# A change to a kernel

A Trainium2 kernel in raw Bass. Each change is traced through the code before it is run; then its result is given, and at the end why.

## The inputs

From the reference program:

~~~python
kernel_name = 'mk_perceiver_d1_seqx_r2_ac9f15'
~~~

The reference program's inputs, by name, type and shape:

~~~text
x: float32 [1, 256, 2048]
ctx_4096: float32 [1, 25088, 2048]
L0_attn_Wq: float32 [2048, 64, 32]
L0_attn_bq: float32 [64, 32]
L0_attn_Wk: float32 [2048, 64, 8]
L0_attn_bk: float32 [64, 8]
L0_attn_Wv: float32 [2048, 64, 8]
L0_attn_bv: float32 [64, 8]
L0_ffn_W_base: float32 [2048, 2048]
L0_ffn_b_base: float32 [2048]
L0_ffn_W_gate: float32 [8, 2048]
L0_ffn_A: float32 [8, 16, 2048]
L0_ffn_B: float32 [8, 2048, 16]
~~~

## The kernel

This version passes the check below. Parts that the changes do not touch are left out, as marked.

~~~python
from contextlib import ExitStack
import concourse.bass as bass
from concourse import mybir
F32 = mybir.dt.float32
U32 = mybir.dt.uint32
ALU = mybir.AluOpType
ACT = mybir.ActivationFunctionType
AX = mybir.AxisListType
F32R = mybir.dt.float32r
BF16 = mybir.dt.bfloat16
P = 128
BANK = 512
LN_EPS = 1e-5
# ... lines 14 to 19 stand in the diff
OUT_BANK = 6
def perceiver_block(nc, x, ctx, wq, bq, wk, bk, wv, bv, w_base, b_base, w_gate, lora_a, lora_b, out):
    _, TOK, DIM = x.shape
    KEYS = ctx.shape[1]
    DH, HEADS = bq.shape
    KVH = bk.shape[1]
    REP = HEADS // KVH
    EXPERTS, RANK, _ = lora_a.shape
    OUTF = w_base.shape[0]
    TT = TOK // P
    DC = DIM // P
    KB = 512
    KT = KB // P
    NB = KEYS // KB
    PIECES = 4
# ... lines 35 to 38 left out
    FB = OUTF // KB
    OCT = P // 8
    SQ = 32
    QR = P // SQ
    QF = DIM // QR
    RG = KB // SQ
    HALF = QF // 2
    CH = DC // 2
    RING_CH = 4
    RING_TR = 4
    LEAD = 3
    AHEAD = 3
    assert TT == 2 and QKC == BANK and ER == P and NB * KB == KEYS and NB % 2 == 1 and DIM == PIECES * BANK
    X_GROUPS = TT * DC // 4
    G_X0 = 0
    G_PT = G_X0 + X_GROUPS
    G_X1 = G_PT + TT * NB
    G_A = G_X1 + X_GROUPS
# ... lines 57 to 60 left out
    X_START = (G_X0, G_X1)
# ... lines 62 to 66 left out
    PC = QKC // P
# ... lines 68 to 81 left out
    with ExitStack() as stack:
        def sem(name):
            return stack.enter_context(nc.semaphore(name))
# ... lines 85 to 90 left out
        def put(at, name, shape, dt=F32):
            return nc.alloc_sbuf_tensor_at(name, shape, dt, offset=at)
        def sb(name, shape, dt=F32):
            size = 4
            for n in shape[1:]:
                size *= n
            return put(room(size), name, shape, dt)
        KIB = 1024
        at_raw = room(16 * KIB)
        at_quart = room(32 * KIB)
        at_hi = room(32 * KIB)
        at_lo = room(32 * KIB)
        at_chunk = room(16 * KIB)
# ... lines 104 to 109 stand in the diff
        tr = put(at_tr, "tr", [P, RING_TR, KB])
        ch_hi = put(at_chunk, "ch_hi", [P, RING_CH, KB], F32R)
        ch_lo = put(at_chunk + 8 * KIB, "ch_lo", [P, RING_CH, KB], F32R)
        probs = put(at_probs, "probs", [P, TT, KB])
        pt_hi = put(at_probs + 4 * KIB, "pt_hi", [P, TT, KT, P], F32R)
        pt_lo = put(at_probs + 8 * KIB, "pt_lo", [P, TT, KT, P], F32R)
        wq_in = put(at_probs + 12 * KIB, "wq_in", [P, DIM])
        wq_out = put(at_probs + 20 * KIB, "wq_out", [P, QKC])
        win = put(at_probs + 12 * KIB, "win", [P, P // SQ, DIM // QR])
        stage = put(at_probs + 20 * KIB, "stage", [P, 4 * P])
        stage2 = put(at_probs + 12 * KIB, "stage2", [P, 4 * P])
        stages = (stage, sb("stage_b", [P, 4 * P]))
        at_b = room(8 * KIB)
        b_nat = put(at_b, "b_nat", [P, DC, ER])
        x1_sum = put(at_b, "x1_sum", [P, TT, QKC])
        scrap = put(at_b + 4 * KIB, "scrap", [P, TT, QKC])
        at_acc = room(16 * KIB)
        acc = put(at_acc, "acc", [P, TT, DIM])
        more_hi = put(at_acc, "more_hi", [P, RING_CH, KB], F32R)
        more_lo = put(at_acc + 8 * KIB, "more_lo", [P, RING_CH, KB], F32R)
        xt_hi = sb("xt_hi", [P, DC, TOK], F32R)
# ... lines 131 to 136 stand in the diff
        x_nat = put(at_quart, "x_nat", [P, TT, DIM])
        side_rows = put(at_quart + 16 * KIB, "side_rows", [P, DIM])
        w_rows = (put(at_quart + 24 * KIB, "w_rows0", [P, KT, BANK]), put(at_probs + 12 * KIB, "w_rows1", [P, KT, BANK]),
                  put(at_raw, "w_rows2", [P, KT, BANK]), put(at_raw + 8 * KIB, "w_rows3", [P, KT, BANK]))
        a_nat = put(at_quart + 24 * KIB, "a_nat", [P, DIM])
        k_nat = put(at_probs, "k_nat", [P, TT, 3, QKC], BF16)
        q_nat = put(at_quart, "q_nat", [P, TT, 3, QKC], BF16)
        qk_rest = put(at_quart + 6 * KIB, "qk_rest", [P, TT, QKC])
# ... lines 145 to 155 left out
        v_dup = put(at_lo, "v_dup", [P, TT, KVH, 2, DH])
        att_t = put(at_lo, "att_t", [P, 4, 4, P])
        scrap2 = put(at_lo, "scrap2", [P, TT, QKC])
        o_norm = put(at_lo + 8 * KIB, "o_norm", [P, KVH, P])
        b_t = put(at_lo + 12 * KIB, "b_t", [P, OUTF])
        b_base_all = put(at_lo + 20 * KIB, "b_base_all", [P, OUTF])
# ... lines 162 to 169 left out
        neg_max = sb("neg_max", [P, 2, TT])
        blk_max = sb("blk_max", [P, TT])
        alpha = sb("alpha", [P, 2, TT])
        row_sum = sb("row_sum", [P, TT])
        denom = sb("denom", [P, TT])
        denom_s = sb("denom_s", [P, TT])
        stats = sb("stats", [P, TT, 4, 6])
        mean_var = sb("mean_var", [P, TT, 2])
        var_eps = sb("var_eps", [P, TT])
        std = sb("std", [P, TT])
        ln_a = sb("ln_a", [P, TT])
        ln_b = sb("ln_b", [P, TT])
        late_at = [at_lo + 28 * KIB]
        late_end = at_lo + 32 * KIB
        def late(name, shape, dt=F32):
# ... lines 185 to 191 left out
        att_max = late("att_max", [P, 2, 8])
        att_rs = late("att_rs", [P, 2, 32])
        gate_m = late("gate_m", [P, TT])
        gate_e = late("gate_e", [P, TT, EXPERTS])
        gate_s = late("gate_s", [P, TT])
        gate_r = late("gate_r", [P, TT])
        gate_p = late("gate_p", [P, TT, EXPERTS])
        top8 = late("top8", [P, TT, 8])
        top_i = late("top_i", [P, TT, 8], U32)
        top_f = late("top_f", [P, TT, 2])
        top_s = late("top_s", [P, TT])
        top_w = late("top_w", [P, TT, 2])
        pick = late("pick", [P, TT, 2, EXPERTS])
        route = late("route", [P, TT, EXPERTS])
        hw = late("hw", [P, TT, ER])
        hw_t = late("hw_t", [P, TT, P])
        late_at = [at_probs + KIB * 4]
        late_end = at_probs + KIB * 8
        o_sum = late("o_sum", [P, TT, 2])
        o_mean = late("o_mean", [P, TT])
        mean4 = late("mean4", [P, TT])
        cross = late("cross", [P, TT])
        square = late("square", [P, TT])
        shift = late("shift", [P, TT])
        var3 = late("var3", [P, TT])
        lg = late("lg", [P, TT, EXPERTS])
        ln3_a = late("ln3_a", [P, TT])
        ln3_b = late("ln3_b", [P, TT])
        warm = late("warm", [P, 4])
        ps = stack.enter_context(nc.psum_tensor("ps", [P, 8, BANK], F32))
        qk_dram = nc.dram_tensor("qk_dram", (2, 3, KVH, TOK, DH), BF16)
        wq_dram = nc.dram_tensor("wq_dram", (DIM, QKC), F32)
        wt_dram = nc.dram_tensor("wt_dram", (DC, P, OUTF), F32)
        wp_dram = nc.dram_tensor("wp_dram", (PC, P, OUTF), F32)
# ... lines 226 to 231 stand in the diff
        wq_loaded = sem("wq_loaded")
        wq_half = sem("wq_half")
        wq_summed = sem("wq_summed")
        wq_stored = sem("wq_stored")
        group_done = sem("group_done")
        hi_drained = sem("hi_drained")
        lo_drained = sem("lo_drained")
        plain_done = sem("plain_done")
        plain_drained = sem("plain_drained")
        nat_hi_ready = sem("nat_hi_ready")
        nat_ready = [sem(f"nat_ready{j}") for j in range(PIECES)]
        chunk_transposed = sem("chunk_transposed")
# ... lines 244 to 249 left out
        xhat_ready = sem("xhat_ready")
# ... lines 251 to 257 left out
        out_ready = sem("out_ready")
# ... lines 259 to 308 left out
        wk_rows = wk.rearrange("(a c i) d h -> a i c (d h)", a=QR, i=SQ)
        wv_rows = wv.rearrange("(a c i) d h -> a i c (d h)", a=QR, i=SQ)
        wq_rows = wq_dram.rearrange("(a c i) n -> a i c n", a=QR, i=SQ)
# ... lines 312 to 315 left out
        class Turn:
            def __init__(self, i, step, off=0):
                self.i, self.step, self.off, self.parity = i, step, off, (1 + step) % 2
                self.first = isinstance(i, int) and i < 0
                self.last = isinstance(i, int) and 2 * i + 1 + step == NB - 1
                self.over = isinstance(i, int) and 2 * i + 1 + step == NB
                self.second = isinstance(i, int) and 2 * i + 1 + step == 1
            def times(self, n, plus=0):
# ... lines 324 to 329 stand in the diff
            return SCORE_BANK + v - PIECES if by_tiles and v >= PIECES else OUT_BANK + v % 2
        FIRST = Turn(-1, 1)
        START = (Turn(0, 0), Turn(0, 1))
        PAIRS = (NB - 3) // 2
        WQ_PAIRS = DC // 2
        LAST_M = PAIRS - WQ_PAIRS
        assert LAST_M == OUTF // P - 1
        REST = (Turn(PAIRS, 0), Turn(PAIRS, 1))
# ... lines 338 to 343 left out
        def in_w_pairs(eng, work):
            with eng.Fori(0, PAIRS - WQ_PAIRS) as m:
                for step in range(2):
                    work(Turn(m, step, WQ_PAIRS), m)
        block = stack.enter_context(nc.Block())
        @block.sync
        def _(sp):
            def load_rows(j, src):
# ... lines 352 to 360 stand in the diff
            def load_in_chunks(to, src, a, done):
                sp.dma_start(to.rearrange("p (c a i) -> p a c i", a=QR, i=SQ)[:, a],
                             src[:, a * QF:(a + 1) * QF].rearrange("p (c i) -> p c i", i=SQ)).then_inc(done, 16)
            def load_win(m):
                for a in range(QR):
                    sp.dma_start(win[a * SQ:(a + 1) * SQ],
                                 w_base[bass.ds(m * P, P), a * QF:(a + 1) * QF].rearrange("(r j) x -> j r x", j=SQ)
                                 ).then_inc(win_loaded, 16)
            def store_turned(m, k):
                sp.wait_ge(win_turned, m * 5 + k + 1)
                if k < 4:
                    to, of = wt_dram[4 * k:4 * k + 4, :, bass.ds(m * P, P)], stages[k % 2]
                else:
                    to, of = wp_dram[:, :, bass.ds(m * P, P)], stage2
                sp.dma_start(to.rearrange("c p o -> p c o"), of[:].rearrange("p (c o) -> p c o", c=4)).then_inc(wt_stored[k], 16)
            for t in range(TT):
                for half in range(2):
# ... lines 378 to 386 stand in the diff
            def next_block(turn, m=None):
                step = turn.step if m is not None else None
                quarter = ctx_quarter
# ... lines 390 to 403 stand in the diff
                    sp.wait_ge(nat_ready[j], turn.times(1, 1))
                    load_rows(j + 2, ctx_rows(turn.times(KB), j + 2))
                    if j == 0 and step == 1:
                        store_turned(m, 4)
                if step == 0:
                    store_turned(m, 2)
                if step == 1:
# ... lines 411 to 422 stand in the diff
            sp.wait_ge(wq_stored, 16 * DC)
            load_win(0)
            in_w_pairs(sp, next_block)
            def load_expert(e):
                sp.dma_start(b_nat[:, :, e * RANK:(e + 1) * RANK],
                             lora_b[e].rearrange("(o p) r -> p o r", p=P)).then_inc(b_loaded, 16)
            next_block(REST[0], LAST_M)
            for e in range(EXPERTS // 2):
                load_expert(e)
            def load_w_rows(j, src):
                for a in range(QR):
                    sp.dma_start(w_rows[j][a * SQ:(a + 1) * SQ], src[a][:, 4 * j:4 * j + 4, :]).then_inc(w_rows_loaded[j], 16)
            last_row0 = REST[1].times(KB)
            sp.wait_ge(chunk_transposed, DC * (NB - 1) + CH)
            store_turned(LAST_M, 3)
            for j in range(2):
                sp.wait_ge(nat_ready[j + 2], NB - 1)
                load_rows(j, ctx_rows(last_row0, j))
# ... lines 441 to 443 left out
            sp.wait_ge(chunk_transposed, DC * NB)
# ... lines 445 to 448 left out
            sp.wait_ge(nat_ready[0], NB)
            load_rows(2, ctx_rows(last_row0, 2))
            store_turned(LAST_M, 4)
            sp.wait_ge(nat_ready[1], NB)
            load_rows(3, ctx_rows(last_row0, 3))
# ... lines 454 to 456 left out
            for j in range(2, PIECES):
                sp.wait_ge(nat_ready[j], NB)
# ... lines 459 to 461 left out
            for a in range(QR):
                load_in_chunks(side_rows[64:64 + EXPERTS, :], w_gate, a, gate_loaded)
            for n, rows in ((1, wq_rows), (2, wv_rows)):
                for j in range(PIECES):
                    sp.wait_ge(nat_ready[j], NB + n)
                    load_w_rows(j, rows)
# ... lines 468 to 472 left out
            def heads_back(w, to, parts):
                sp.wait_ge(qk_stored, TT * (2 - w) * 16)
                for k, part in enumerate(parts):
                    for t in range(TT):
                        at = P // TT * t + KVH * k
                        sp.dma_start(to[at:at + KVH], qk_dram[w, part, :, t * P:(t + 1) * P]).then_inc(qk_back, 16)
            store_qk(0, 1, k_nat)
            sp.wait_ge(nat_ready[0], NB + 3)
            for a in range(QR):
                load_in_chunks(a_nat[:], lora_a.rearrange("e r d -> (e r) d"), a, a_loaded)
            sp.wait_ge(nat_ready[1], NB + 3)
            heads_back(1, k_t, K_PARTS)
            store_qk(1, 0, q_nat)
            for j in range(2, PIECES):
                sp.wait_ge(nat_ready[j], NB + 3)
# ... lines 488 to 490 left out
            for i in range(FB * TT):
                ob, t = i // TT, i % TT
                sp.wait_ge(y_ready, i + 1)
                sp.dma_start(out_dram[:, t, ob * KB:(ob + 1) * KB], x2_b[:, t, ob * KB:(ob + 1) * KB]).then_inc(stored, 16)
            sp.wait_ge(stored, 16 * FB * TT)
        @block.gpsimd
        def _(pool):
            pool.memset(ident[:, :], 0.0).then_inc(consts_set, 1)
            pool.memset(ones[:, :], 1.0).then_inc(consts_set, 1)
            pool.iota(iota8[:, :], [[1, EXPERTS]], base=0, channel_multiplier=0,
                      allow_small_or_imprecise_dtypes=True).then_inc(consts_set, 1)
# ... lines 502 to 504 left out
            pool.wait_ge(consts_set, 3)
            pool.affine_select(out=ident[:, :], in_=ident[:, :], compare_op=ALU.not_equal, fill=1.0,
                               base=0, pattern=[[-1, P]], channel_multiplier=1).then_inc(consts, 1)
            for t in range(TT):
                pool.memset(acc[:, t, :], 0.0).then_inc(acc_updated, 1)
            def lo_piece(j, ready):
                pool.wait_ge(nat_hi_ready, ready)
                for t in range(KT):
                    last = pool.tensor_tensor(nat_lo[:, j, t], raw[:, j % 2, t], nat_hi[:, j, t].bitcast(F32), ALU.subtract)
                last.then_inc(nat_ready[j], 1)
            def split_block(turn, pieces=range(PIECES)):
# ... lines 516 to 521 stand in the diff
                    pool.dma_start(wq_in[:], wq[bass.ds(i * (2 * P) + step * P, P)].rearrange("p d h -> p (d h)")
                                   ).then_inc(wq_loaded, 16)
                    split_block(Turn(i, step), range(2))
                    pool.wait_ge(wq_loaded, i * 32 + 16 * step + 16)
                    pool.tensor_tensor(w4[:, :, 0], w4[:, :, 0], w4[:, :, 1], ALU.add).then_inc(wq_half, 1)
                    pool.tensor_tensor(w4[:, :, 2], w4[:, :, 2], w4[:, :, 3], ALU.add).then_inc(wq_half, 1)
                    pool.wait_ge(wq_half, i * 4 + 2 * step + 2)
                    pool.tensor_tensor(wq_out[:], w4[:, :, 0], w4[:, :, 2], ALU.add).then_inc(wq_summed, 1)
# ... lines 530 to 548 left out
            for j in range(PIECES - 1):
# ... lines 550 to 552 left out
                last.then_inc(nat_ready[j], 1)
            def load_base(w):
                if w < BASE_W:
                    of = wt_dram[w % DC, :, w // DC * KB:(w // DC + 1) * KB]
                else:
                    of = wp_dram[w % PC, :, (w - BASE_W) // PC * KB:((w - BASE_W) // PC + 1) * KB]
# ... lines 559 to 571 left out
            pool.wait_ge(xhat_ready, 2 * TT)
            pool.wait_ge(lo_drained, G_A)
            def sums(src, out, rows, before):
                quads = src[rows].rearrange("p (n j) -> p n j", j=REP)
                first, second = half_sum[0][rows], half_sum[1][rows]
                pool.tensor_tensor(first, quads[:, :, 0], quads[:, :, 1], ALU.add).then_inc(a_summed, 1)
                pool.tensor_tensor(second, quads[:, :, 2], quads[:, :, 3], ALU.add).then_inc(a_summed, 1)
                pool.wait_ge(a_summed, before + 2)
                for c in range(PC):
                    cols = slice(c * P, (c + 1) * P)
                    to = out[rows, cols].rearrange("p (a b g) -> p b a g", a=QR, b=PC)
                    pool.tensor_tensor(to, first[:, cols].rearrange("p (b a g) -> p b a g", a=QR, b=PC),
                                       second[:, cols].rearrange("p (b a g) -> p b a g", a=QR, b=PC),
                                       ALU.add).then_inc(a_summed, 1)
                pool.wait_ge(a_summed, before + 2 + PC)
            pool.wait_ge(gate_loaded, 16 * QR)
            sums(side_rows, gate_sum, slice(64, 64 + EXPERTS), 0)
            pool.wait_ge(a_loaded, 16 * QR)
# ... lines 590 to 599 left out
            def add_bias(piece):
                t, cols = piece // FB, slice(piece % FB * KB, (piece % FB + 1) * KB)
# ... lines 602 to 612 left out
        def _(act):
            def bank4(bank):
                return ps[:, bank, :].rearrange("p (a m) -> p a m", a=4)
            def hi_group(g, bank, dst, src):
                act.wait_ge(group_done, g + 1)
                act.copy(dst, src).then_inc(hi_drained, 1)
            def plain_group(h, dst):
                act.wait_ge(plain_done, h + 1)
                act.copy(dst, bank4(PLAIN_BANK + h % 2)).then_inc(plain_drained, 1)
            def hi_x_tile(g0, tile):
                for k in range(tile * X_GROUPS // TT, (tile + 1) * X_GROUPS // TT):
                    hi_group(g0 + k, k % X_RING, xt_hi[:, (k % 4) * 4:(k % 4) * 4 + 4, (k // 4) * P:(k // 4 + 1) * P],
                             bank4(k % X_RING))
            def hi_chunk(number, c):
                act.wait_ge(chunk_transposed, number + 1)
                if not isinstance(number, int) or number >= RING_CH:
                    act.wait_ge(chunk_used, number + 1 - RING_CH)
# ... lines 630 to 633 left out
            def hi_piece(j, loads, free, users):
                act.wait_ge(raw_loaded[j], loads)
                if users is not None:
                    act.wait_ge(users, free)
                act.copy(nat_hi[:, j], raw[:, j % 2]).then_inc(nat_hi_ready, 1)
            def softmax(turn, q):
                new, old = 1 - turn.parity, turn.parity
                act.wait_ge(max_ready, turn.times(TT, q + 1))
                act.activation(probs[:, q, :], ps[:, SCORE_BANK + TT * new + q, :], ACT.Exp,
                               bias=neg_max[:, new, q:q + 1],
                               accum_out=row_sum[:, q:q + 1]).then_inc(probs_ready, 1)
                act.activation(alpha[:, new, q:q + 1], neg_max[:, old, q:q + 1], ACT.Exp,
                               bias=neg_max[:, new, q:q + 1], scale=-1.0).then_inc(alpha_ready, 1)
            def probs_group(turn, q):
                hi_group(turn.times(TT, G_PT + q - TT), q, pt_hi[:, q], bank4(q))
# ... lines 649 to 677 stand in the diff
            for turn in START:
                iteration(turn)
            in_pairs(act, iteration)
            in_w_pairs(act, lambda turn, m: iteration(turn))
            for turn in REST:
                iteration(turn)
            end = Turn(NB // 2, 0)
            for q in range(TT):
                softmax(end, q)
            late_row_piece(end, 2)
            for q in range(TT):
                probs_group(end, q)
            late_row_piece(end, 3)
# ... lines 691 to 694 left out
            def wk_piece(j):
                w_piece(0, j, out_ready, 8 * (NB - 1) + PIECES + j + 1)
# ... lines 697 to 704 left out
            hi_x_tile(G_X1, 0)
# ... lines 706 to 708 left out
            hi_x_tile(G_X1, 1)
            def first_parts(n, to):
                for t in range(TT):
                    act.wait_ge(qkv_done, n * TT + t + 1)
                    act.copy(to[:, t, 0].rearrange("p (g d) -> p g d", g=KVH),
                             ps[:, QKV_BANKS[n] + t, :].rearrange("p (d g) -> p g d", g=KVH)).then_inc(qk_part1, 1)
            def second_parts(n, to):
                for t in range(TT):
                    act.wait_ge(qk_rested, n * TT + t + 1)
                    act.copy(to[:, t, 1], qk_rest[:, t]).then_inc(qk_part2, 1)
# ... lines 719 to 725 left out
            def keep_base(ob):
# ... lines 727 to 730 left out
                act.activation(base_x[:, 0, ob * KB:(ob + 1) * KB], ps[:, 0, :], ACT.Copy,
# ... lines 732 to 745 left out
            src = ps[:, QKV_BANKS[2], :].rearrange("p (d g) -> p g d", g=KVH)
            act.copy(v_dup[:, 0, :, 0, :], src).then_inc(v_copied[0], 1)
            act.copy(v_dup[:, 0, :, 1, :], src).then_inc(v_copied[0], 1)
            def v_group(k):
                t, half = k // 2, k % 2
                act.wait_ge(plain_done, H_V + k + 1)
                for j in range(2):
                    rows, col = slice(DH * j, DH * (j + 1)), (KVH + 1) * j + 4 * half
                    tokens = bank4(PLAIN_BANK + k % 2)[rows].rearrange("p g (m j) -> p g m j", j=2)[:, :, :, j]
                    last = act.copy(v_t[rows, t, :, col:col + 4].rearrange("p m g -> p g m"), tokens)
                    if j == 1:
                        last.then_inc(plain_drained, 1)
            def exponent(o):
                act.wait_ge(att_shifted, o + 1)
                act.activation(att_e[:, o % 2, :], att_e[:, o % 2, :], ACT.Exp, scale=SCALE).then_inc(att_exped, 1)
            for w in range(RING_CH, PRE_W + RING_CH):
                hi_base(w)
                k = w - RING_CH
                if k in A_AFTER:
                    for g in A_AFTER[k]:
                        hi_group(G_A + g, G_A + g, ag_hi[:, 4 * g:4 * g + 4, 0:ER], bank4(MID_BANK + (G_A + g) % 2))
                if k == GATE_AFTER:
                    hi_group(G_GATE, G_GATE, ag_hi[:, :, ER:AG],
                             ps[:, MID_BANK + G_GATE % 2, 0:DC * EXPERTS].rearrange("p (c n) -> p c n", c=DC))
                if k == SUM_AFTER:
                    act.wait_ge(nat_ready[1], NB + 3)
                    hi_group(G_SUM, G_SUM, sum_hi[:, :, 0:ER], bank4(MID_BANK + G_SUM % 2))
                if k == GSUM_AFTER:
                    hi_group(G_GSUM, G_GSUM, sum_hi[:, :, ER:AG],
# ... lines 775 to 803 left out
            act.activation(warm[:, 0:1], ones[:, 0:1], ACT.Sqrt)
# ... lines 805 to 812 left out
            for t in range(TT):
                hi_group(G_OC + t, G_OC + t, oc_hi[:, :, t * P:(t + 1) * P], bank4(PLAIN_BANK + t))
# ... lines 815 to 819 left out
            act.activation(warm[:, 1:2], ones[:, 0:1], ACT.Exp)
            for w in range(MORE_W + RING_CH, MORE_W + RING_CH + EXP_AT):
                hi_base(w)
            for t in range(TT):
                act.wait_ge(gate_max, 1)
                act.activation(gate_e[:, t, :], lg[:, t, :], ACT.Exp, bias=gate_m[:, t:t + 1],
# ... lines 826 to 831 left out
        def _(dve):
# ... lines 833 to 838 left out
            def bank4(bank):
                return ps[:, bank, :].rearrange("p (a m) -> p a m", a=4)
            def lo_group(g, dst, src, hi):
                dve.wait_ge(hi_drained, g + 1)
                dve.tensor_tensor(dst, src, hi.bitcast(F32), ALU.subtract).then_inc(lo_drained, 1)
            def lo_x_tile(g0, tile):
                for k in range(tile * X_GROUPS // TT, (tile + 1) * X_GROUPS // TT):
                    c, t = slice((k % 4) * 4, (k % 4) * 4 + 4), slice((k // 4) * P, (k // 4 + 1) * P)
                    lo_group(g0 + k, xt_lo[:, c, t], bank4(k % X_RING), xt_hi[:, c, t])
# ... lines 848 to 857 left out
            def normalise(t, src, dst):
                to = dst[:, t, :].rearrange("p (c a i) -> p a c i", a=QR, i=SQ)
                from_ = src[:, t, :].rearrange("p (a c i) -> p a c i", a=QR, i=SQ)
                dve.tensor_scalar(to, from_, mean_var[:, t, 0:1], ln_a[:, t:t + 1],
                                  ALU.subtract, ALU.mult).then_inc(xhat_ready, 1)
            for t in range(TT):
                for i in range(4):
                    if i % 2 == 0:
                        dve.wait_ge(x_loaded[t][i // 2], 16)
                    last = dve.bn_stats(stats[:, t, i, :], x_in[:, t, i * 512:(i + 1) * 512])
                link(last)
                variance(t)
# ... lines 870 to 893 stand in the diff
                    dve.wait_ge(max_ready, turn.times(TT))
                    dve.wait_ge(scores_ready, turn.times(1))
                else:
                    dve.wait_ge(chunk_used, turn.times(DC))
                dve.tensor_reduce(blk_max[:, q:q + 1], ps[:, SCORE_BANK + TT * new + q, :], AX.X, ALU.max,
                                  negate=True).then_inc(blkmax_ready, 1)
                dve.wait_ge(blkmax_ready, turn.times(TT, q + 1 - TT))
                dve.tensor_tensor(neg_max[:, new, q:q + 1], neg_max[:, old, q:q + 1],
                                  blk_max[:, q:q + 1], ALU.min).then_inc(max_ready, 1)
            def rescale(turn):
                dve.wait_ge(acc_updated, turn.times(8, 2 - 8))
                dve.wait_ge(denom_ready, turn.times(1))
                dve.wait_ge(alpha_ready, turn.times(TT))
                dve.tensor_tensor(denom_s[:, :], denom[:, :], alpha[:, 1 - turn.parity, :], ALU.mult).then_inc(denom_scaled, 1)
                dve.wait_ge(denom_scaled, turn.times(1))
                dve.tensor_tensor(denom[:, :], denom_s[:, :], row_sum[:, :], ALU.add).then_inc(denom_ready, 1)
            def add_pieces(turn, vs):
                for v in vs:
                    dc, q = piece_of(v, turn.over)
                    piece = acc[:, q, dc * BANK:(dc + 1) * BANK]
                    dve.wait_ge(out_ready, turn.times(8, v + 1 - 8))
# ... lines 915 to 917 left out
            def add_late_piece(turn, v):
                dc, q = piece_of(v, False)
                piece = acc[:, q, dc * BANK:(dc + 1) * BANK]
                dve.wait_ge(out_ready, turn.times(8, v + 1 - 16))
                dve.scalar_tensor_tensor(piece, piece, alpha[:, turn.parity, q:q + 1], ps[:, out_bank(v, False), :],
                                         ALU.mult, ALU.add).then_inc(acc_updated, 1)
            def probs_group(turn, q):
                lo_group(turn.times(TT, G_PT + q - TT), pt_lo[:, q], bank4(q), pt_hi[:, q])
            ADD_AFTER = {9: 0, 11: 1, 13: 2, 15: 3, 17: 4}
            ADD_LATE_AFTER = {3: 5, 5: 6, 7: 7}
            def turn_win(m, k):
# ... lines 929 to 935 left out
                if k < 4:
                    src, dst = win[:].rearrange("p r (c i) -> p c r i", i=SQ)[:, 4 * k:4 * k + 4], stages[k % 2]
                else:
                    src, dst = stage[:].rearrange("p (r c i) -> p c r i", r=4, i=SQ), stage2
                dve.transpose(dst[:].rearrange("p (c r j) -> p c r j", c=4, j=SQ), src).then_inc(win_turned, 1)
            def iteration(turn, m=None):
                lagging = not turn.first and not turn.second
                if not turn.first:
                    for q in range(TT):
                        maximum(turn, q)
                for c in range(LEAD, DC if turn.last else DC + LEAD):
# ... lines 947 to 953 stand in the diff
                        add_late_piece(turn, ADD_LATE_AFTER[c])
                    if c == 7 and not turn.first:
                        probs_group(turn, 1)
                        rescale(turn)
                    if c in ADD_AFTER and not turn.first:
                        add_pieces(turn, (ADD_AFTER[c],))
                    if m is not None and (turn.step, c) in TURN_AFTER:
                        turn_win(m, TURN_AFTER[turn.step, c])
            iteration(FIRST)
# ... lines 963 to 996 left out
            lo_x_tile(G_X1, 0)
# ... lines 998 to 1000 left out
            def lo_w_piece(n, j):
                dve.wait_ge(nat_hi_ready, (NB + n) * PIECES + j + 1)
                dve.tensor_tensor(nat_lo[:, j], w_rows[j][:], nat_hi[:, j].bitcast(F32), ALU.subtract).then_inc(nat_ready[j], 1)
# ... lines 1004 to 1006 left out
            lo_x_tile(G_X1, 1)
# ... lines 1008 to 1024 left out
            def keep_base(ob):
# ... lines 1026 to 1029 left out
                dve.tensor_scalar(base_x[:, 1, ob * KB:(ob + 1) * KB], ps[:, 1, :], ln_b[:, 1:2], None,
# ... lines 1031 to 1044 left out
            src = ps[:, QKV_BANKS[2] + 1, :].rearrange("p (d g) -> p g d", g=KVH)
            dve.tensor_copy(v_dup[:, 1, :, 0, :], src).then_inc(v_copied[1], 1)
            dve.tensor_copy(v_dup[:, 1, :, 1, :], src).then_inc(v_copied[1], 1)
# ... lines 1048 to 1057 left out
            for w in range(RING_CH, PRE_W + RING_CH):
# ... lines 1059 to 1061 left out
                if k in A_AFTER:
                    for g in A_AFTER[k]:
                        lo_group(G_A + g, ag_lo[:, 4 * g:4 * g + 4, 0:ER], bank4(MID_BANK + (G_A + g) % 2),
                                 ag_hi[:, 4 * g:4 * g + 4, 0:ER])
                if k == GATE_AFTER:
                    lo_group(G_GATE, ag_lo[:, :, ER:AG],
                             ps[:, MID_BANK + G_GATE % 2, 0:DC * EXPERTS].rearrange("p (c n) -> p c n", c=DC), ag_hi[:, :, ER:AG])
                if k == SUM_AFTER:
                    lo_group(G_SUM, sum_lo[:, :, 0:ER], bank4(MID_BANK + G_SUM % 2), sum_hi[:, :, 0:ER])
                if k == GSUM_AFTER:
                    lo_group(G_GSUM, sum_lo[:, :, ER:AG],
# ... lines 1073 to 1110 left out
            for t in range(TT):
# ... lines 1112 to 1114 left out
                dve.tensor_scalar(oc_nat[:, t, :].rearrange("p (c a x) -> p a c x", c=PC, a=QR),
                                  o_nat[:, t, :].rearrange("p (a c x) -> p a c x", c=PC, a=QR),
                                  o_mean[:, t:t + 1], None, ALU.subtract).then_inc(oc_ready, 1)
            def lo_oc(t):
                lo_group(G_OC + t, oc_lo[:, :, t * P:(t + 1) * P], bank4(PLAIN_BANK + t), oc_hi[:, :, t * P:(t + 1) * P])
# ... lines 1120 to 1183 left out
            def with_base(ob):
                for t in range(TT):
                    piece = slice(ob * KB, (ob + 1) * KB)
                    link(dve.scalar_tensor_tensor(x2_b[:, t, piece], base_x[:, t, piece], ln3_a[:, t:t + 1], x2_b[:, t, piece],
                                                  ALU.mult, ALU.add))
            def result(ob):
                for t in range(TT):
                    piece = slice(ob * KB, (ob + 1) * KB)
# ... lines 1192 to 1205 left out
        def _(pe):
# ... lines 1207 to 1211 left out
            def group(g, bank, ins, back=RING):
                if not isinstance(g, int) or g >= back:
                    pe.wait_ge(lo_drained, g + 1 - back)
                for a, src in enumerate(ins):
                    last = pe.transpose(ps[:, bank, a * P:(a + 1) * P], src, ident[:, :])
                last.then_inc(group_done, 1)
            def x_groups(n, g0, src, tiles=range(TT)):
                for k in [k for k in range(X_GROUPS) if k // 4 in tiles]:
                    if k % 4 == 0:
                        pe.wait_ge(xhat_ready, TT * n + k // 4 + 1)
                    if k == 2 and n == 1:
                        pe.wait_ge(acc_updated, 8 * (NB - 1) + 2 + PIECES + 2)
                    group(g0 + k, k % X_RING, back=k + 1 if k < X_RING else X_RING, ins=
                          [src[:, k // 4, ((k % 4) * 4 + a) * P:((k % 4) * 4 + a + 1) * P] for a in range(4)])
            def x_part(part, c, t):
                return part[:, c, t * P:(t + 1) * P]
            def plain_group(h, ins):
                if h >= 2:
                    pe.wait_ge(plain_drained, h - 1)
                for a, src in enumerate(ins):
# ... lines 1232 to 1240 stand in the diff
                                   ch_hi[:, c % RING_CH, :], ch_lo[:, c % RING_CH, :], start=(c == 0), stop=(c == DC - 1))
                    if q == 0 and c == DC - 1:
                        last.then_inc(scores_ready, 1)
                last.then_inc(chunk_used, 1)
            def probs_group(turn, q):
                pe.wait_ge(probs_ready, turn.times(TT, q + 1 - TT))
                group(turn.times(TT, G_PT + q - TT), q, [probs[:, q, a * P:(a + 1) * P] for a in range(4)])
            def weighted_piece(turn, v):
                if v == 0:
                    pe.wait_ge(lo_drained, turn.times(TT, G_PT))
                dc, q = piece_of(v, turn.over)
                pe.wait_ge(nat_ready[dc], turn.times(1))
                if not (turn.over and v >= PIECES):
                    pe.wait_ge(acc_updated, turn.times(8, v + 1 - 8))
# ... lines 1255 to 1257 left out
                last.then_inc(out_ready, 1)
            def late_piece(turn, v):
                dc, q = piece_of(v, False)
                pe.wait_ge(nat_ready[dc], turn.times(1, -1))
                pe.wait_ge(acc_updated, turn.times(8, v + 1 - 16))
# ... lines 1263 to 1265 left out
                last.then_inc(out_ready, 1)
            def iteration(turn):
                lagging = not turn.first and not turn.second
                for c in range(DC):
                    chunk_scores(turn, c)
                    if c in LATE_AFTER and lagging:
                        late_piece(turn, LATE_AFTER[c])
                    if c in (2, 3) and not turn.first:
                        probs_group(turn, c - 2)
                    if c in PIECE_AFTER and not turn.first:
                        weighted_piece(turn, PIECE_AFTER[c])
            iteration(FIRST)
# ... lines 1278 to 1290 left out
            x_groups(1, G_X1, x_nat, tiles=(0,))
            weighted_piece(end, TT * PIECES - 1)
            bias = (side_rows[0:1, 0:QKC], side_rows[32:32 + REP, 0:QKC], side_rows[0:1, QKC:2 * QKC])
            bias_ones = (ones[0:1, :], ones[32:32 + REP, :], ones[0:1, :])
            def projection(n, c, t):
                last = product(QKV_BANKS[n] + t, x_part(xt_hi, c, t), x_part(xt_lo, c, t),
# ... lines 1297 to 1306 left out
            for t in range(TT):
                projection_bias(0, t)
                pe.wait_ge(lo_drained, G_X1 + X_GROUPS // TT * (t + 1))
                for c in range(DC):
                    if c % 4 == 0:
                        pe.wait_ge(nat_ready[c // 4], NB + 1)
                    projection(0, c, t)
                    if t == 0 and c == 11:
                        x_groups(1, G_X1, x_nat, tiles=(1,))
            for n in (1, 2):
# ... lines 1317 to 1322 left out
                for c in range(DC):
                    if c % 4 == 0:
                        pe.wait_ge(nat_ready[c // 4], NB + n + 1)
# ... lines 1326 to 1332 left out
            def base_chunk(w):
                ob, c = w // DC, w % DC
                split_done(w)
                for t in range(TT):
                    if c == 0 and ob:
                        pe.wait_ge(base_kept[t], ob)
                    last = product(t, x_part(xt_hi, c, t), x_part(xt_lo, c, t),
# ... lines 1340 to 1351 left out
            def chunk_cols(src, c):
                return src[:, c * P:(c + 1) * P]
            def gate_group(g, src, count):
                pe.wait_ge(lo_drained, g - 1)
                for c in range(count):
                    last = pe.transpose(ps[:, MID_BANK + g % 2, c * EXPERTS:(c + 1) * EXPERTS],
                                        chunk_cols(src[64:64 + EXPERTS], c),
                                        ident[64:64 + EXPERTS, 64:64 + EXPERTS])
                last.then_inc(group_done, 1)
            for w in range(PRE_W):
                base_chunk(w)
                if w in A_AFTER:
                    if 0 in A_AFTER[w]:
                        pe.wait_ge(a_loaded, 16 * QR)
                        pe.wait_ge(qk_rested, 2 * TT)
                    for g in A_AFTER[w]:
                        group(G_A + g, MID_BANK + (G_A + g) % 2, [chunk_cols(a_nat, 4 * g + a) for a in range(4)])
                if w == GATE_AFTER:
                    pe.wait_ge(gate_loaded, 16 * QR)
                    gate_group(G_GATE, side_rows, DC)
                if w == SUM_AFTER:
                    pe.wait_ge(a_summed, 2 * (2 + PC))
                    group(G_SUM, MID_BANK + G_SUM % 2, [chunk_cols(a_sum, a) for a in range(PC)])
# ... lines 1375 to 1383 left out
                if w == PRE_W - 2:
                    pe.wait_ge(qk_back, 16 * TT * (len(Q_PARTS) + len(K_PARTS)))
                    pe.wait_ge(lo_drained, G_GSUM + 1)
# ... lines 1387 to 1399 left out
            def router_chunks(first, end_):
                for c in range(first, end_):
                    for t in range(TT):
                        if c == 0:
                            pe.wait_ge(base_kept[t], FB)
                        last = product(t, x_part(xt_hi, c, t), x_part(xt_lo, c, t), ag_hi[:, c, :], ag_lo[:, c, :],
# ... lines 1406 to 1438 left out
            for t in range(TT):
                pe.wait_ge(oc_ready, t + 1)
                group(G_OC + t, PLAIN_BANK + t, [chunk_cols(oc_nat[:, t], c) for c in range(PC)], back=t + 1)
            router_chunks(14, DC)
            for t in range(TT):
                pe.wait_ge(lo_drained, G_OC + t + 1)
# ... lines 1445 to 1458 left out
            def experts_out(ob):
                for t in range(TT):
                    pe.matmul(ps[:, SUM_BANKS[ob] + t, :], hw_t[:, t, :], b_t[:, ob * KB:(ob + 1) * KB],
# ... lines 1462 to 1478 left out
QKV_BANKS = (6, 4, 6)
# ... lines 1480 to 1505 left out
~~~

## The check

Each version is built for the chip and then run in the instruction-level simulator with its race detector on. The run must end, and the outputs must be finite and agree with the reference within bounds. A version can fail by a data race, a semaphore race, a deadlock, NaN or inf, wrong values, a read of memory that it has not written, or a refusal by the build. The simulator fills memory that was never written with NaN and refuses most reads of bytes that still belong to an earlier tile. The race detector takes semaphore waits and drains, with what follows from them, as order. Queue order serves between TensorE's matmuls and transposes, except in the row-tile case below; on another engine it does not order a compute instruction's write after an earlier compute instruction's read, whatever the distance. It also counts as data races, when nothing orders them, two engines on one PSUM bank and 32-partition quadrant, reads included; two matmuls from different row tiles of one tiling mode into one bank and quadrant; and two Pool instructions in which different Q7 cores both read or both write the same 16 partitions, the cores being counted from each operand's start partition. A wait on an engine's compute instruction covers its earlier compute instructions. Most reads of SBUF or PSUM bytes last written under another tensor's name are refused, padding included.

## Change 1, to the kernel above

~~~diff
--- before.py
+++ after.py
@@ -14,6 +14,7 @@
 LOWEST = -3.0e38
 RING = 2
 X_RING = 4
+X0_BANKS = (0, 1, 6, 7)
 PLAIN_BANK = 2
 SCORE_BANK = 2
 MID_BANK = 4
@@ -104,6 +105,7 @@
         at_probs = room(22 * KIB)
         raw = put(at_raw, "raw", [P, 2, KT, BANK])
         quart = put(at_quart, "quart", [P, 2, RG, HALF])
+        quart0 = put(at_lo, "quart0", [P, 2, RG, HALF])
         nat_hi = put(at_hi, "nat_hi", [P, PIECES, KT, BANK], F32R)
         nat_lo = put(at_lo, "nat_lo", [P, PIECES, KT, BANK], F32R)
         at_tr = room(8 * KIB)
@@ -131,6 +133,7 @@
         xt_lo = sb("xt_lo", [P, DC, TOK], F32R)
         ident = sb("ident", [P, P])
         ones = sb("ones", [P, P])
+        early_exp = sb("early_exp", [P, 1])
         iota8 = sb("iota8", [P, EXPERTS])
         x_in = put(at_hi, "x_in", [P, TT, DIM])
         x_hat0 = put(at_hi + 16 * KIB, "x_hat0", [P, TT, DIM])
@@ -226,6 +229,7 @@
         x_loaded = [[sem(f"x_loaded{t}_{half}") for half in range(2)] for t in range(TT)]
         raw_loaded = [sem(f"raw_loaded{j}") for j in range(PIECES)]
         quart_loaded = [sem(f"quart_loaded{h}") for h in range(2)]
+        quart0_loaded = [sem(f"quart0_loaded{h}") for h in range(2)]
         bias_loaded = sem("bias_loaded")
         consts = sem("consts")
         consts_set = sem("consts_set")
@@ -324,6 +328,8 @@
                 if isinstance(self.i, int):
                     return n * (2 * self.i + 1 + self.step) + plus
                 return self.i * (2 * n) + n * (2 * self.off + 1 + self.step) + plus
+        def x0_part(part, k):
+            return part[:, k // TT * 4:k // TT * 4 + 4, k % TT * P:(k % TT + 1) * P]
         def piece_of(v, by_tiles):
             return (v % PIECES, v // PIECES) if by_tiles else (v // TT, v % TT)
         def out_bank(v, by_tiles):
@@ -352,9 +358,9 @@
                 sp.dma_start(raw[:, j % 2], src).then_inc(raw_loaded[j], 16)
             def ctx_rows(row0, j):
                 return ctx[0, bass.ds(row0, KB), j * BANK:(j + 1) * BANK].rearrange("(t p) d -> p t d", p=P)
-            def load_quarters(h, src):
+            def load_quarters(h, src, to=quart, done=quart_loaded):
                 for a in range(QR):
-                    sp.dma_start(quart[a * SQ:(a + 1) * SQ, h], src(a)).then_inc(quart_loaded[h], 16)
+                    sp.dma_start(to[a * SQ:(a + 1) * SQ, h], src(a)).then_inc(done[h], 16)
             def ctx_quarter(row0, h):
                 return lambda a: ctx[0, bass.ds(row0, KB), a * QF + h * HALF:a * QF + (h + 1) * HALF].rearrange(
                     "(r j) x -> j r x", j=SQ)
@@ -378,9 +384,14 @@
                     cols = slice(half * DIM // 2, (half + 1) * DIM // 2)
                     sp.dma_start(x_in[:, t, cols], x_dram[:, t, cols]).then_inc(x_loaded[t][half], 16)
             for h in range(2):
-                load_quarters(h, ctx_quarter(0, h))
+                load_quarters(h, ctx_quarter(0, h), quart0, quart0_loaded)
+            load_quarters(0, ctx_quarter(KB, 0))
             for j in range(2):
                 load_rows(j, ctx_rows(0, j))
+            load_quarters(1, ctx_quarter(KB, 1))
+            for j in range(2):
+                sp.wait_ge(nat_ready[j], 1)
+                load_rows(j + 2, ctx_rows(0, j + 2))
             def next_quarters(turn, h, src):
                 sp.wait_ge(chunk_transposed, turn.times(DC, CH * (h + 1)))
                 load_quarters(h, src)
@@ -390,14 +401,12 @@
                 next_quarters(turn, 0, quarter(turn.times(KB, KB), 0))
                 if step == 1:
                     store_turned(m, 3)
-                if not turn.first and not turn.second:
-                    for j in range(2):
-                        sp.wait_ge(nat_ready[j + 2], turn.times(1))
-                        load_rows(j, ctx_rows(turn.times(KB), j))
+                for j in range(2):
+                    sp.wait_ge(nat_ready[j + 2], turn.times(1))
+                    load_rows(j, ctx_rows(turn.times(KB), j))
                 if step == 0:
                     store_turned(m, 0)
-                if not turn.first:
-                    next_quarters(turn, 1, quarter(turn.times(KB, KB), 1))
+                next_quarters(turn, 1, quarter(turn.times(KB, KB), 1))
                 if step == 0:
                     store_turned(m, 1)
                 for j in range(2):
@@ -411,12 +420,6 @@
                     for k in (3, 4):
                         sp.wait_ge(wt_stored[k], m * 16 + 16)
                     load_win(m + 1)
-                if turn.first:
-                    next_quarters(turn, 1, quarter(turn.times(KB, KB), 1))
-                    for j in range(2):
-                        sp.wait_ge(nat_ready[j + 2], turn.times(1, 1))
-                        load_rows(j, ctx_rows(turn.times(KB, KB), j))
-            next_block(FIRST)
             for turn in START:
                 next_block(turn)
             in_pairs(sp, next_block)
@@ -516,6 +519,7 @@
                 for j in pieces:
                     lo_piece(j, turn.times(PIECES, j + 1))
             w4 = wq_in[:].rearrange("p (n j) -> p n j", j=REP)
+            pool.wait_ge(chunk_transposed, DC)
             split_block(FIRST)
             with pool.Fori(0, WQ_PAIRS) as i:
                 for step in range(2):
@@ -649,29 +653,30 @@
             def row_piece(turn, j):
                 hi_piece(j, turn.times(16, 16), turn.times(8, 2 * j + 2 - 8), None if turn.first else out_ready)
             def late_row_piece(turn, j):
-                hi_piece(j, turn.times(16), turn.times(8, 2 * j + 2 - 16), out_ready)
-            FIRST_ROWS = {4: 0, 6: 1, 13: 2, 16: 3}
+                hi_piece(j, turn.times(16), turn.times(8, 2 * j + 2 - 16), None if turn.second else out_ready)
+            FIRST_ROWS = {16: 0, 18: 1}
+            SECOND_ROWS = {15: 0, 18: 1}
             ROWS = {11: 0, 15: 1}
             def iteration(turn):
-                lagging = not turn.first and not turn.second
+                late = {} if turn.first else {8: 2, 11: 3} if turn.second else {LEAD: 2, 7: 3}
                 for c in range(LEAD, DC if turn.last else DC + LEAD):
                     hi_chunk(turn.times(DC, c), c)
                     if c == LEAD and not turn.first:
                         for q in range(TT):
                             softmax(turn, q)
-                        if lagging:
-                            late_row_piece(turn, 2)
                     if c in (6, 7) and not turn.first:
                         probs_group(turn, c - 6)
-                    if c == 7 and lagging:
-                        late_row_piece(turn, 3)
-                    rows = FIRST_ROWS if turn.first else ROWS
+                    if c in late:
+                        late_row_piece(turn, late[c])
+                    rows = FIRST_ROWS if turn.first else SECOND_ROWS if turn.second else ROWS
                     if c in rows:
                         row_piece(turn, rows[c])
             for t in range(TT):
                 deviation(0, t)
-            for t in range(TT):
-                hi_x_tile(G_X0, t)
+            act.wait_ge(consts_set, 3)
+            act.activation(early_exp[:, 0:1], ones[:, 0:1], ACT.Exp)
+            for k in range(X_GROUPS):
+                hi_group(G_X0 + k, X0_BANKS[k % X_RING], x0_part(xt_hi, k), bank4(X0_BANKS[k % X_RING]))
             for c in range(LEAD):
                 hi_chunk(c, c)
             iteration(FIRST)
@@ -870,24 +875,31 @@
             factors(0, slice(0, TT), 1, ln_a, ln_b)
             for t in range(TT):
                 normalise(t, x_in, x_hat0)
-            for t in range(TT):
-                lo_x_tile(G_X0, t)
+            def lo_x0(k):
+                lo_group(G_X0 + k, x0_part(xt_lo, k), bank4(X0_BANKS[k % X_RING]), x0_part(xt_hi, k))
+            for k in range(X_GROUPS - LEAD):
+                lo_x0(k)
             def transpose_chunk(number, c, blocks):
                 if not isinstance(number, int) or number >= RING_TR:
                     dve.wait_ge(chunk_split, number + 1 - RING_TR)
+                zeroth = isinstance(number, int) and number < DC
                 if c % CH == 0:
-                    dve.wait_ge(quart_loaded[c // CH % 2], blocks)
-                src = quart[:, c // CH % 2].rearrange("p r (c i) -> p c r i", i=SQ)[:, c % CH]
+                    if zeroth:
+                        dve.wait_ge(quart0_loaded[c // CH % 2], 16 * QR)
+                    else:
+                        dve.wait_ge(quart_loaded[c // CH % 2], blocks)
+                src = (quart0 if zeroth else quart)[:, c // CH % 2].rearrange("p r (c i) -> p c r i", i=SQ)[:, c % CH]
                 dve.transpose(tr[:, c % RING_TR, :].rearrange("p (r i) -> p r i", i=SQ), src).then_inc(chunk_transposed, 1)
             def lo_chunk(number, c):
                 dve.wait_ge(chunk_hi, number + 1)
                 dve.tensor_tensor(ch_lo[:, c % RING_CH, :], tr[:, c % RING_TR, :], ch_hi[:, c % RING_CH, :].bitcast(F32),
                                   ALU.subtract).then_inc(chunk_split, 1)
             for c in range(AHEAD):
-                transpose_chunk(c, c, 16 * QR)
+                transpose_chunk(c, c, 0)
             for c in range(LEAD):
                 lo_chunk(c, c)
-                transpose_chunk(c + AHEAD, c + AHEAD, 16 * QR)
+                transpose_chunk(c + AHEAD, c + AHEAD, 0)
+                lo_x0(X_GROUPS - LEAD + c)
             def maximum(turn, q):
                 new, old = 1 - turn.parity, turn.parity
                 if q == 0:
@@ -947,7 +959,7 @@
                     lo_chunk(turn.times(DC, c), c)
                     n = c + AHEAD
                     if n < DC or not turn.last:
-                        transpose_chunk(turn.times(DC, n), n, turn.times(16 * QR, 16 * QR * (2 if n >= DC else 1)))
+                        transpose_chunk(turn.times(DC, n), n, turn.times(16 * QR, 16 * QR * (n // DC)))
                     if c == 6 and not turn.first:
                         probs_group(turn, 0)
                     if c in ADD_LATE_AFTER and lagging:
@@ -1232,9 +1244,15 @@
                     last = pe.transpose(ps[:, PLAIN_BANK + h % 2, a * P:(a + 1) * P], src, ident[:, :])
                 last.then_inc(plain_done, 1)
             pe.wait_ge(consts, 1)
-            x_groups(0, G_X0, x_hat0)
-            pe.wait_ge(lo_drained, G_X0 + X_GROUPS)
+            for k in range(X_GROUPS):
+                if k < TT:
+                    pe.wait_ge(xhat_ready, k + 1)
+                group(G_X0 + k, X0_BANKS[k % X_RING],
+                      [x_hat0[:, k % TT, (k // TT * 4 + a) * P:(k // TT * 4 + a + 1) * P] for a in range(4)],
+                      back=X_RING)
             def chunk_scores(turn, c):
+                if turn.first and c % 4 == 0:
+                    pe.wait_ge(lo_drained, G_X0 + TT * (c // 4 + 1))
                 pe.wait_ge(chunk_split, turn.times(DC, c + 1))
                 for q in range(TT):
                     last = product(SCORE_BANK + TT * turn.parity + q, x_part(xt_hi, c, q), x_part(xt_lo, c, q),
~~~

### Trace

1. The hunks in order:
 - `X0_BANKS = (0, 1, 6, 7)`: banks of the first x transposes.
 - `quart0` at `at_lo`: aliases `nat_lo`.
 - `early_exp` [P,1]: 4 bytes per partition.
 - `quart0_loaded[2]`: two semaphores.
 - `x0_part`: slices xt_hi/xt_lo, tile k%2, chunk group k//2.
 - `load_quarters` gains `to` and `done`.
 - SP prologue: block 0 quarters to quart0, block 1 quarters to quart, then rows 0..3 of block 0.
 - `next_block`: conditions dropped, `next_block(FIRST)` removed.
 - Pool: `wait_ge(chunk_transposed, DC)` before `split_block(FIRST)`.
 - ACT: rows moved between turns, early Exp, x groups in the new order.
 - DVE: `lo_x0` interleaved, quart0 for chunks below DC, new `blocks` count.
 - PE: x groups in the new order, `lo_drained` waits inside `chunk_scores`.

2. Sizes. DIM = 4·512 = 2048, DC = 16, QF = 512, HALF = 256, RG = 16. quart0 takes 2·16·256·4 = 32 KiB, exactly the `at_lo` region. The SBUF growth is 4 bytes before any rounding; the full total cannot be formed because allocations are left out.

3. Does `nat_lo` overwrite quart0 before its readers finish? DVE reads quart0 in `transpose_chunk` for numbers 0..15, each incrementing `chunk_transposed`. Pool waits for 16 before its first `nat_lo` write. DVE itself waited `quart0_loaded[0]` and `[1]` at 64 (chunks 0 and 8; four DMAs of 16 each), so the DMA writes are ordered as well. Those reads come before any nat_lo write, so the last name written is quart0. Closed by `pool.wait_ge(chunk_transposed, DC)`.

4. Quart counts. FIRST has times(n) = 0. Its loop runs c = 3..18, hence n = 6..21. At n = 8 the chunk is zeroth and waits quart0_loaded[1]. At n = 16 the number is 16, not zeroth, and blocks = 0 + 64·1 = 64 on quart_loaded[0], met by block 1's first load. In Turn(0,0), n = 8 gives 64 on quart_loaded[1] (block 1), and n = 16 gives 128 (block 2). In turn k, n = 8 gives 64k and n = 16 gives 64(k+1), which matches block k being the k-th load into quart. SP loads block 2's half 0 after `chunk_transposed` 16+8 = 24, when chunks 16..23 have been read and DVE has passed its wait for 64; half 1 waits for 32. Neither a WAR nor an early increment remains.

5. The x groups on PE. k = 0 waits xhat_ready 1 and reads tile 0; k = 1 waits 2 and reads tile 1; later k alternate. `back=X_RING` gives no wait for k = 0..3, and k = 4 waits lo_drained 1, k = 7 waits 4. Bank k%4 of X0_BANKS was last used by group k-4, whose ACT read precedes its DVE read through hi_drained. PE input `(k//2*4+a)` of tile k%2 matches `x0_part` on both drains. Subtraction reads one PSUM operand and one SBUF operand, which the Trainium skill's PSUM page permits for VectorE (at most one tensor input from PSUM). Layout and banks agree.

6. Can the interleaving deadlock? DVE does lo_x0(0..4), then transposes 0..2, then lo_chunk(0), transpose 3, lo_x0(5), and so on to lo_x0(7). ACT does all eight hi groups first, then hi_chunk(0). ACT's eighth group needs PE group 7, which needs lo_drained 4; five are issued before DVE waits for any chunk_hi. Thus ACT reaches hi_chunk(0), chunk_transposed is already up to 3, and lo_chunk(0) is released. transpose 4 needs chunk_split 1, already issued earlier by lo_chunk(0). No cycle.

7. Are scores computed on drained x? PE waits lo_drained 2 at c = 0, 4 at c = 4, 6 at c = 8, 8 at c = 12. Groups 2m and 2m+1 are the two tiles of chunks 4m..4m+3, so each count covers exactly the chunks read next; lo_drained implies hi_drained. FIRST writes SCORE_BANK + 0 + q = banks 2 and 3, while undrained x groups occupy only 0, 1, 6, 7. That is why the banks moved. Later users: probs_group of Turn(0,0) writes banks 0 and 1, and weighted pieces write 6 and 7, both after PE's wait for 8 at c = 12 of FIRST. No bank collision.

8. Early Exp. `ones` is set by a Pool memset; three consts_set increments are printed before the wait, and ACT waits for all 3. The affine select increments a different semaphore. `early_exp` has no visible reader. Harmless.

9. Rows of block 0. ACT FIRST: piece 0 at c = 16 and piece 1 at c = 18, raw_loaded 16, users None. These nat_hi bytes overlay x_in. Is x_in still being read? ACT has already waited group_done 8; PE had waited xhat_ready 2, hence both normalise reads are done. Pieces 2 and 3 overlay x_hat0, read by the PE groups that the same group_done wait covers. Closed.

10. SP and raw. After pieces 0 and 1 load, SP waits nat_ready[0] ≥ 1 and loads piece 2 into slot 0, likewise piece 3 into slot 1. Pool gives nat_ready[0] after nat_hi_ready 1, so both readers of raw are done. ACT c = 16 needs chunk 16, hence quart half 0 of block 1, loaded before any of these SP waits. SP can proceed.

11. Turn(0,0) on ACT. late = {8: 2, 11: 3}: loads = times(16) = 16, users None, correct for a first use. c = 8 needs chunk 24 (quart half 1 of block 1, already loaded) and chunk_used 21, PE's c = 4. c = 11 needs chunk 27. nat_hi_ready becomes 3 and 4, the values Pool's FIRST split waits for. SP then sees nat_ready[2] ≥ 1 and [3] ≥ 1, and loads block 1 rows 0 and 1 (raw_loaded 32) before its wait for chunk_transposed 32. Row 0 at c = 15 wants 32 and out_ready 2; row 1 at c = 18 wants out_ready 4. nat_hi_ready then is 5 and 6, matching times(4, j+1) = 4+j+1 in Pool's pair loop.

12. Does PE wait on something behind ACT's row waits? PIECE_AFTER is left out; DVE's ADD_AFTER takes v = 3 at c = 15. v = 0..3 need nat_ready[0..1] = 1 from FIRST. v = 4 needs nat_ready[2] = 1, from ACT c = 8, before either row wait. At ACT c = 18, chunks through local 18 have been split into ch_hi, so PE is not short of chunks for the pieces the adds need. No cycle shows.

13. Turn(0,1) and steady turns. late = {3: 2, 7: 3}: at Turn(0,1), loads = 32, out_ready 16+6-16 = 6, so block 0's v = 4 and 5 are finished before nat_hi piece 2 is replaced; SP loaded it after nat_ready[0] ≥ 2. The same order of late 2, 3 then rows 0, 1 keeps nat_hi_ready in step. Register turns have `first` and `second` false, so their schedule is the former lagging one. The last turn keeps `n < DC or not turn.last`, so no load beyond the last block is awaited.

14. Forecast: no fault was found. The riskiest access is quart0 under nat_lo, closed by Pool's wait for chunk_transposed 16; next is the early start of scores, closed by the stepped lo_drained waits and banks 0, 1, 6, 7. Residual doubt lies in the PIECE_AFTER table and the allocator lines left out.

Verdict before the run: it passes the check (chance of passing: 88 in 100).

### Result

The version passed the check. It also gave the right result on a Trainium2 chip.

## Why change 1 passed

A near version failed with a data race:

~~~text
RaceCondition: Single-core race (core 0)
READ(ones_75) without proper synchronization with prior op WRITE(ones_75) which is Pool instruction #6, but this READ is only synchronized with Pool instructions through #4.
Prior Instruction I-772 :  PL Memset out=[dt.float32@ones_75_set:[[128, 128], [1, 128]]] mode=Const constant=1065353216  update:S[consts_set]++1
Current Instruction I-1303 : ACT Activation out=[dt.float32@early_exp_76_set:[[1, 128], [1, 1]]] in=[dt.float32@ones_75_set:[[128, 128], [1, 1]], 0, 1, 0] func=ActivationFunctionType.Exp 
~~~

From that version to this one:

~~~diff
--- before.py
+++ after.py
@@ -674,4 +674,5 @@
             for t in range(TT):
                 deviation(0, t)
+            act.wait_ge(consts_set, 3)
             act.activation(early_exp[:, 0:1], ones[:, 0:1], ACT.Exp)
             for k in range(X_GROUPS):
~~~

The easiest place to break is the added `act.activation(early_exp[:, 0:1], ones[:, 0:1], ACT.Exp)`. It reads `ones`, which Pool writes with `pool.memset(ones[:, :], 1.0).then_inc(consts_set, 1)`, and ACT shares no queue with Pool. The line that keeps it right is `act.wait_ge(consts_set, 3)`: the printed increments are ident's memset, ones' memset and the iota, so the full count covers ones.

The near version lacks only that wait. Its message names the pair: the memset of `ones_75`, Pool instruction #6, which updates `consts_set`, and the Exp activation into `early_exp_76_set`. ACT was then "only synchronized with Pool instructions through #4", so nothing ACT had waited for earlier covered the memset. The rule comes from the message and from the architecture page of the Trainium skill: engines run in parallel and synchronize only through semaphores.

The other large risk, `quart0` lying under `nat_lo`, is held by `pool.wait_ge(chunk_transposed, DC)`: DC is 16, and the sixteen zeroth chunks are the only readers of quart0. The early scores are held by the stepped `lo_drained` waits of 2, 4, 6 and 8. What the chip would return without the ACT wait was not run.

The trace in hindsight. The forecast was right. Step 8 decided the race that the near version shows: it tied `ones` to the Pool memset and to the wait for all 3. Step 14 ranked quart0 first; step 3 closes that with the 16 transposes.

Step 1 misorders the SP prologue: rows 0 and 1 of block 0 are loaded before block 1's second half goes to `quart`; no later step depends on that.

Step 12 skips a link in "split into ch_hi, so PE is not short": PE waits `chunk_split`, which DVE's `lo_chunk` raises after writing `ch_lo`, while `ch_hi` is ACT's.

Step 2's total and step 12's piece order rested on left-out lines; the passing run settles that the build fits and that this order does not deadlock.

To carry over. When a change adds an instruction that reads a constant set by another engine, even if its output is unused, check that its engine first waits for the semaphore count covering that write.
